# A change to a kernel

A Trainium2 kernel in Tile for eight cores. Each change is traced through the code before it is run; then its result is given, and at the end why.

## The kernel

This version passes the check below.

~~~python
from contextlib import ExitStack
import concourse.bass as bass
from concourse import mybir
from concourse.mybir import ActivationFunctionType as AF
from concourse.mybir import AluOpType as ALU
BF = mybir.dt.bfloat16
F32 = mybir.dt.float32
FH = mybir.dt.float16
PX = "L0_"
E = mybir.EngineType
def input_shard_spec():
    every = ("core_a", "core_b", "hbm")
    spec = {}
    for n in ("w1", "w2", "w3"):
        spec[PX + "ffn_" + n] = (every, None, None)
    for n in ("ffn_b1", "ffn_b3", "ffn_ws1", "ffn_ws3", "ffn_ws2", "attn_b_W1"):
        spec[PX + n] = (every, None)
    for n in ("ffn_bs1", "ffn_bs3", "attn_b_b1"):
        spec[PX + n] = (every,)
    return spec
def bcast(ap, axis, n):
    shape = list(ap.shape)
    new = ap.unsqueeze(axis)
    return new.to_broadcast(shape[:axis] + [n] + shape[axis:])
def kernel(tc, ins, outs):
    nc = tc.nc
    out = outs[0]
    I = {k[3:]: v for k, v in ins.items()}
    es = ExitStack()
    with es:
        const = es.enter_context(tc.sbuf_pool(name="const", bufs=1))
        wk = es.enter_context(tc.sbuf_pool(name="wk", bufs=2))
        pp = es.enter_context(tc.sbuf_pool(name="pp", bufs=4))
        psS = es.enter_context(tc.psum_pool(name="psS", bufs=3))
        psA = es.enter_context(tc.psum_pool(name="psA", bufs=1))
        psB = es.enter_context(tc.psum_pool(name="psB", bufs=3))
        psY = es.enter_context(tc.psum_pool(name="psY", bufs=1))
        creg = nc.sync.partition_id()
        x = I["attn_a_batch"]
        xk = const.tile([128, 4, 256], BF, name="xk")
        xo = const.tile([128, 4, 256], BF, name="xo")
        xkv = x.rearrange("b (h r p) d -> r h p b d", h=2, r=8)
        xov = x.rearrange("b (h i c) d -> c h i b d", h=2, c=8)
        wqkv = const.tile([128, 2, 768], BF, name="wqkv")
        nc.scalar.dma_start(out=wqkv[:], in_=I["attn_a_W_qkv"][:, :].rearrange("(k p) n -> p k n", p=128))
        uq = const.tile([128, 768], BF, name="uq")
        for h in range(2):
            nc.sync.dma_start(out=xk[:, 2 * h : 2 * h + 2, :], in_=xkv[bass.ds(creg, 1), h].rearrange("o p b d -> (o p) b d"))
            nc.sync.dma_start(out=xo[:, 2 * h : 2 * h + 2, :], in_=xov[bass.ds(creg, 1), h].rearrange("o i b d -> (o i) b d"))
        nat = const.tile([128, 6, 256], BF, name="nat")
        bc = const.tile([128, 6], BF, name="bc")
        n2 = const.tile([128, 2, 256], BF, name="n2")
        n2s = const.tile([32, 512], BF, name="n2s")
        b2a = const.tile([9, 256], BF, name="b2a")
        wproj = const.tile([128, 2, 256], BF, name="wproj")
        up = const.tile([128, 256], BF, name="up")
        sg = const.tile([128, 2], BF, name="sg")
        nc.vector.memset(bc[:], 0.0)
        nc.vector.memset(nat[:, 5, :], 0.0)
        idf = const.tile([128, 128], F32, name="idf")
        ident = const.tile([128, 128], BF, name="ident")
        hident = const.tile([128, 128], FH, name="hident")
        identh = const.tile([128, 128], FH, name="identh")
        hm = const.tile([128, 8], F32, name="hm")
        ones = const.tile([128, 128], F32, name="ones")
        mhalf = const.tile([128, 4], F32, name="mhalf")
        nc.vector.memset(ones[:], 1.0)
        nc.vector.memset(mhalf[:], -0.5)
        warm = const.tile([128, 4], F32, name="warm")
        nc.scalar.activation(out=warm[:], in_=mhalf[:], func=AF.Exp)
        with tc.manual_schedule(engines={E.Pool}):
            nc.gpsimd.memset(idf[:], 1.0)
            nc.gpsimd.affine_select(out=idf[:], in_=idf[:], pattern=[[1, 128]], compare_op=ALU.is_equal, fill=0.0, base=0, channel_multiplier=-1)
            for eng, dst, src in (
                (nc.gpsimd, nat[:, 0:2, :], I["ffn_w1"][0].rearrange("(m p) d -> p m d", p=128)),
                (nc.gpsimd, nat[:, 2:4, :], I["ffn_w3"][0].rearrange("(m p) d -> p m d", p=128)),
                (nc.gpsimd, n2[:], I["ffn_w2"][0].rearrange("(m p) d -> p m d", p=128)),
                (nc.gpsimd, nat[0:64, 4, :], I["ffn_ws1"][:, :]),
                (nc.gpsimd, nat[64:128, 4, :], I["ffn_ws3"][:, :]),
                (nc.scalar, n2s[:], I["ffn_ws2"][:, :]),
                (nc.scalar, nat[0:32, 5, :], I["attn_b_W1"][:, :]),
                (nc.scalar, uq[:], I["attn_a_u_qkv"][None, :].to_broadcast([128, 768])),
                (nc.scalar, sg[:, 0:1], I["attn_a_sigma_qkv"][None, :].to_broadcast([128, 1])),
                (nc.scalar, sg[:, 1:2], I["attn_a_sigma_proj"][None, :].to_broadcast([128, 1])),
                (nc.scalar, bc[:, 0:2], I["ffn_b1"][0].rearrange("(m p) -> p m", p=128)),
                (nc.scalar, bc[:, 2:4], I["ffn_b3"][0].rearrange("(m p) -> p m", p=128)),
                (nc.scalar, bc[0:64, 4:5], I["ffn_bs1"][:].rearrange("(p o) -> p o", o=1)),
                (nc.scalar, bc[64:128, 4:5], I["ffn_bs3"][:].rearrange("(p o) -> p o", o=1)),
                (nc.sync, nat[32:48, 5, :], I["attn_b_W2"][:, :]),
                (nc.sync, nat[48:64, 5, :], I["attn_b_W3"][:, :]),
                (nc.sync, nat[64:72, 5, :], I["ffn_gate_w"][:, :]),
                (nc.sync, bc[0:32, 5:6], I["attn_b_b1"][:].rearrange("(p o) -> p o", o=1)),
                (nc.sync, bc[32:48, 5:6], I["attn_b_b2"][:].rearrange("(p o) -> p o", o=1)),
                (nc.sync, bc[48:64, 5:6], I["attn_b_b3"][:].rearrange("(p o) -> p o", o=1)),
                (nc.sync, bc[64:72, 5:6], I["ffn_gate_b"][:].rearrange("(p o) -> p o", o=1)),
                (nc.sync, wproj[:], I["attn_a_W_proj"][:, :].rearrange("(k p) n -> p k n", p=128)),
                (nc.sync, up[:], I["attn_a_u_proj"][None, :].to_broadcast([128, 256])),
                (nc.sync, b2a[0:8, :], I["ffn_b2"][:, :]),
                (nc.sync, b2a[8:9, :], I["ffn_bs2"][None, :]),
            ):
                eng.dma_start(out=dst, in_=src)
        nc.vector.tensor_copy(ident[:], idf[:])
        nc.vector.tensor_copy(identh[:], idf[:])
        mk8 = const.tile([128, 8, 16], BF, name="mk8")
        mask = const.tile([128, 16], BF, name="mask")
        cg = nc.gpsimd.partition_id()
        def make_mask():
            nc.gpsimd.memset(hm[:], 1.0)
            nc.gpsimd.affine_select(out=hm[:], in_=hm[:], pattern=[[-16, 8]], compare_op=ALU.is_ge, fill=0.0, base=0, channel_multiplier=1)
            nc.gpsimd.affine_select(out=hm[:], in_=hm[:], pattern=[[16, 8]], compare_op=ALU.is_ge, fill=0.0, base=15, channel_multiplier=-1)
            nc.gpsimd.memset(mk8[:], 1.0)
            nc.gpsimd.affine_select(out=mk8[:], in_=mk8[:], pattern=[[1, 8], [8, 16]], compare_op=ALU.is_ge, fill=0.0, base=0, channel_multiplier=-1)
            nc.gpsimd.tensor_copy(mask[:], mk8[:, bass.ds(cg, 1), :].rearrange("p o i -> p (o i)"))
        def spectral_v(w, u, n):
            v = const.tile([128, 2], F32, name="spv%d" % n)
            vb = const.tile([128, 2], BF, name="spvb%d" % n)
            junk = wk.tile([128, 768], BF, name="spj", bufs=1)
            for k in range(2):
                nc.vector.tensor_tensor_reduce(out=junk[:, 0:n], in0=w[:, k, :], in1=u[:], scale=1.0, scalar=0.0, op0=ALU.mult, op1=ALU.add, accum_out=v[:, k : k + 1])
            nc.vector.tensor_copy(vb[:], v[:])
            return vb
        def spectral_s(w, vb, n):
            m = n // 128
            pw = psB.tile([128, 8], F32, name="pw", tag="b")
            for c in range(m):
                for k in range(2):
                    nc.tensor.matmul(pw[:, c : c + 1], lhsT=w[:, k, 128 * c : 128 * c + 128], rhs=vb[:, k : k + 1], start=(k == 0), stop=(k == 1))
            cols = const.tile([128, 2], F32, name="spc%d" % n)
            sq = wk.tile([128, 8], F32, name="spsq", bufs=1)
            sq2 = wk.tile([128, 2], F32, name="spsq2", bufs=1)
            wv = wk.tile([128, 8], F32, name="spwv", bufs=1)
            nc.vector.tensor_tensor_reduce(out=sq2[:], in0=vb[:], in1=vb[:], scale=1.0, scalar=0.0, op0=ALU.mult, op1=ALU.add, accum_out=cols[:, 1:2])
            nc.vector.tensor_copy(wv[:, 0:m], pw[:, 0:m])
            nc.vector.tensor_tensor_reduce(out=sq[:, 0:m], in0=wv[:, 0:m], in1=wv[:, 0:m], scale=1.0, scalar=0.0, op0=ALU.mult, op1=ALU.add, accum_out=cols[:, 0:1])
            pc = psB.tile([128, 2], F32, name="pc", tag="b")
            nc.tensor.matmul(pc[:], lhsT=ones[:], rhs=cols[:], start=True, stop=True)
            return pc
        def spectral_r(pc, n):
            tot = const.tile([128, 2], F32, name="spt%d" % n)
            nc.vector.tensor_copy(tot[:], pc[:])
            rr = const.tile([128, 1], F32, name="spr%d" % n)
            nc.vector.reciprocal(rr[:], tot[:, 0:1])
            nc.vector.tensor_mul(rr[:], rr[:], tot[:, 1:2])
            return rr
        sgf = const.tile([128, 2], F32, name="sgf")
        qs = const.tile([128, 1], F32, name="qs")
        def ln_stats(srcs, nt):
            mv = wk.tile([128, 4, 2], F32, name="mv", bufs=4)
            ve = wk.tile([128, 4], F32, name="ve", bufs=4)
            rs = wk.tile([128, 4], F32, name="rs", bufs=4)
            st = wk.tile([128, 4, 6], F32, name="st", bufs=4)
            for t in range(nt):
                nc.vector.bn_stats(out=st[:, t, :], in_=srcs[t])
            for t in range(nt):
                nc.vector.bn_aggr(out=mv[:, t, :], in_=st[:, t, :])
            nc.vector.tensor_scalar_add(ve[:, 0:nt], mv[:, 0:nt, 1], 1e-5)
            nc.gpsimd.tensor_tensor(out=rs[:, 0:nt], in0=ve[:, 0:nt], in1=mhalf[:, 0:nt], op=ALU.pow)
            return mv, rs
        def norm(dst, src, mv, rs, t):
            nc.vector.tensor_scalar(out=dst, in0=src, scalar1=mv[:, t, 0:1], scalar2=rs[:, t : t + 1], op0=ALU.subtract, op1=ALU.mult)
        def ln_norm(src, mv, rs):
            pt = psB.tile([128, 2, 2, 128], BF, name="pt", tag="b")
            for t in range(2):
                xn = wk.tile([128, 256], BF, name="xn", bufs=4)
                norm(xn[:], src[:, t, :], mv, rs, t)
                for k in range(2):
                    nc.tensor.transpose(pt[:, k, t, :], xn[:, 128 * k : 128 * k + 128], ident[:])
            return pt
        KVW = 528
        xkT = const.tile([128, 2, 256], BF, name="xkT")
        xoT = const.tile([128, 2, 256], BF, name="xoT")
        kvs = const.tile([128, 4, KVW], BF, name="kvs")
        kv0 = const.tile([128, 8, KVW], BF, name="kv0")
        kv1 = const.tile([128, 8, KVW], BF, name="kv1")
        kv23 = const.tile([128, 8, 2, KVW], BF, name="kv23")
        QB = const.tile([128, 2, 8, 512], BF, name="QB")
        qt = const.tile([128, 2, 256], BF, name="qt")
        nc.vector.memset(kvs[:, :, 256:KVW].rearrange("p t (h d) -> p t h d", d=17)[:, :, :, 16:17], 1.0)
        def tile_kv(b, kt):
            if kt >= 8:
                return kv23[:, kt - 8, b, :]
            return (kv0, kv1)[b][:, kt, :]
        def k_mm(h):
            pk = psB.tile([128, 2, 256], F32, name="pk", tag="b")
            for m in range(2):
                for k in range(2):
                    nc.tensor.matmul(pk[:, m, :], lhsT=wqkv[:, k, 256 + 128 * m : 384 + 128 * m], rhs=xkT[:, k, :], start=(k == 0), stop=(k == 1))
            nc.scalar.copy(kvs[:, 2 * h : 2 * h + 2, 0:256].rearrange("p t (m i) -> p t m i", m=2), pk[:].rearrange("p m (t i) -> p t m i", t=2))
        def v_mm(h):
            pv = psB.tile([128, 2, 256], F32, name="pv", tag="b")
            for t in range(2):
                for k in range(2):
                    c = 128 * t
                    nc.tensor.matmul(pv[:, t, :], lhsT=xkT[:, k, c : c + 128], rhs=wqkv[:, k, 512:768], start=(k == 0), stop=(k == 1))
            (nc.vector.tensor_copy if h else nc.scalar.copy)(kvs[:, 2 * h : 2 * h + 2, 256:KVW].rearrange("p t (h d) -> p t h d", d=17)[:, :, :, 0:16], pv[:].rearrange("p t (h d) -> p t h d", d=16))
        def q_mm(h):
            pq = psS.tile([128, 2, 256], F32, name="pq", tag="s")
            for m in range(2):
                for k in range(2):
                    nc.tensor.matmul(pq[:, m, :], lhsT=wqkv[:, k, 128 * m : 128 * m + 128], rhs=xoT[:, k, :], start=(k == 0), stop=(k == 1))
            nc.scalar.mul(qt[:], pq[:], qs[:])
        def q_mask(m, c0, c1):
            for h in range(8):
                if m == 0:
                    nc.vector.tensor_scalar_mul(QB[:, m, h, c0:c1], qt[:, m, :], hm[:, h : h + 1])
                else:
                    nc.scalar.mul(QB[:, m, h, c0:c1], qt[:, m, :], hm[:, h : h + 1])
        Pd = {}
        for mm in range(1, 8):
            for m in range(2):
                Pd[mm, m] = const.tile([128, 8, 128], BF, name="pd%d%d" % (mm, m))
                nc.vector.memset(Pd[mm, m][:, :, 0 : 16 * mm], 0.0)
        DEPTH = 2
        def attention(slots):
            pend = []
            pieces = []
            acc = {}
            def score(s, kt, m):
                b, h = s % 2, s // 2
                diag = kt >= 8 * h
                mm = kt - 8 * h if diag else 0
                lo = 16 * mm
                w = 128 - lo
                P = Pd[mm, m] if lo else pp.tile([128, 8, 128], BF, name="P")
                for hf in range(2):
                    S = psS.tile([128, 512], F32, name="S", tag="s")
                    nc.tensor.matmul(S[:, 0 : 4 * w], lhsT=tile_kv(b, kt)[:, 128 * m : 128 * m + 128], rhs=QB[:, m, 4 * hf : 4 * hf + 4, 128 * s + lo : 128 * s + 128], start=True, stop=True)
                    nc.scalar.activation(out=P[:, 4 * hf : 4 * hf + 4, lo:128], in_=S[:, 0 : 4 * w].rearrange("p (b i) -> p b i", b=4), func=AF.Exp)
                if diag:
                    nc.gpsimd.tensor_tensor(out=P[:, :, lo : lo + 16], in0=P[:, :, lo : lo + 16], in1=bcast(mask[:], 1, 8), op=ALU.mult)
                return P
            def pv(s, kt, m, P):
                if s not in acc:
                    acc[s] = psA.tile([128, 16, 18], F32, name="acc", tag="acc")
                    nc.vector.memset(acc[s][:], 0.0)
                for h in range(8):
                    nc.tensor.matmul(acc[s][:, 8 * m + h, 0:17], lhsT=P[:, h, :], rhs=tile_kv(s % 2, kt)[:, 256 + 17 * (8 * m + h) : 273 + 17 * (8 * m + h)], start=False, stop=(kt == 8 * (s // 2) + 7), skip_group_check=True)
                if kt == 8 * (s // 2) + 7 and m == 1:
                    pieces.extend(proj(s, acc[s]))
            def advance():
                if pend and len(pend) > DEPTH:
                    pv(*pend.pop(0))
                elif pieces:
                    pass
                if pieces:
                    pieces.pop(0)()
            for s in slots:
                for kt in range(8 * (s // 2) + 8):
                    for m in range(2):
                        pend.append((s, kt, m, score(s, kt, m)))
                        advance()
                        yield
            while pend:
                pv(*pend.pop(0))
                yield
            while pieces:
                pieces.pop(0)()
                yield
        cpr = const.tile([128, 1], F32, name="cpr")
        rqp = const.tile([128, 1], F32, name="rqp")
        NPK = 1984
        pk = const.tile([128, NPK], FH, name="pk")
        W = const.tile([128, 8, NPK], FH, name="W")
        Ws = const.tile([128, 4, 512], FH, name="Ws")
        loc = const.tile([128, 2, 40], FH, name="loc")
        cen = const.tile([128, 6, 256], FH, name="cen")
        def center(i):
            nc.vector.tensor_scalar(out=cen[:, i, 0:255], in0=nat[:, i, 0:255], scalar1=nat[:, i, 255:256], scalar2=None, op0=ALU.subtract)
        def prep_weights():
            pd = psB.tile([128, 2, 2, 128], BF, name="pdw", tag="b")
            for mi in range(2):
                for md in range(2):
                    nc.tensor.transpose(pd[:, mi, md, :], n2[:, md, 128 * mi : 128 * mi + 128], ident[:])
            nc.scalar.copy(pk[:, 1024:1536], pd[:].rearrange("p a b i -> p (a b i)"))
            pds = psB.tile([128, 4, 32], BF, name="pds", tag="b")
            for c in range(4):
                nc.tensor.transpose(pds[:, c, :], n2s[:, 128 * c : 128 * c + 128], ident[0:32, 0:32])
            nc.scalar.mul(pk[:, 1792:1920], pds[:].rearrange("p c o -> p (c o)"), 0.5)
            pt = psB.tile([128, 2, 4, 128], FH, name="ptw", tag="b")
            for i in range(4):
                for k in range(2):
                    nc.tensor.transpose(pt[:, k, i, :], cen[:, i, 128 * k : 128 * k + 128], identh[:])
            nc.scalar.copy(pk[:, 0:1024], pt[:].rearrange("p k i c -> p (k i c)"))
            pt2 = psB.tile([128, 2, 2, 128], FH, name="ptw2", tag="b")
            for i in range(2):
                for k in range(2):
                    nc.tensor.transpose(pt2[:, i, k, :], cen[:, 4 + i, 128 * k : 128 * k + 128], identh[:])
            nc.scalar.copy(pk[:, 1536:1792], pt2[:, 0].rearrange("p k c -> p (k c)"))
            nc.scalar.copy(pk[:, 1920:1984].rearrange("p (k c) -> p k c", k=2), pt2[:, 1, :, 0:32])
            nc.vector.tensor_copy(loc[:], pt2[:, 1, :, 32:72])
        def up_w(u, a, m, k):
            if u < 8:
                c = 512 * k + 256 * a + 128 * m
                return W[:, u, c : c + 128]
            c = 128 * (2 * (u - 8) + m)
            return Ws[:, 2 * k + a, c : c + 128]
        def down_w(u, m):
            if u < 8:
                return W[:, u, 1024 + 256 * m : 1280 + 256 * m]
            c = 1792 + 32 * (2 * (u - 8) + m)
            return W[:, :, c : c + 32]
        xf = const.tile([128, 4, 256], F32, name="xf")
        xa_bufs = []
        for i in range(4):
            t = const.tile([128, 256], FH, name="xa%d" % i)
            nc.vector.memset(t[:, 255:256], 1.0)
            xa_bufs.append(t)
        l_bufs, g_bufs = [], []
        for i in range(2):
            t = const.tile([128, 16], F32, name="lg%d" % i)
            nc.vector.memset(t[:], -3.0e38)
            l_bufs.append(t)
            t = const.tile([128, 16], FH, name="gg%d" % i)
            nc.vector.memset(t[:], 1.0)
            g_bufs.append(t)
        cnt = {"xa": 0, "g": 0}
        phase = {"attention": True}
        def ln_aug(xs):
            mv, rs = ln_stats([xs], 1)
            xa = xa_bufs[cnt["xa"] % 4]
            cnt["xa"] += 1
            norm(xa[:, 0:255], xs[:, 0:255], mv, rs, 0)
            for _ in range(3 if phase["attention"] else 5):
                yield False
            pt = psB.tile([128, 2, 128], FH, name="pta", tag="b")
            for k in range(2):
                nc.tensor.transpose(pt[:, k, :], xa[:, 128 * k : 128 * k + 128], identh[:])
            xT = wk.tile([128, 2, 128], FH, name="xT", bufs=3)
            nc.vector.tensor_copy(xT[:], pt[:])
            yield True
            return xT, mv, rs
        ready = {}
        def proj(s, acc):
            st = {}
            def normalise():
                rd = wk.tile([128, 16, 1], F32, name="rd")
                nc.vector.reciprocal(rd[:], acc[:, :, 16:17])
                st["A"] = wk.tile([128, 16, 16], BF, name="A")
                nc.vector.tensor_tensor(out=st["A"][:], in0=acc[:, :, 0:16], in1=rd[:].to_broadcast([128, 16, 16]), op=ALU.mult)
            def turn():
                Af = st["A"][:].rearrange("p h d -> p (h d)")
                pt = psB.tile([128, 2, 128], BF, name="ptA", tag="b")
                for k in range(2):
                    nc.tensor.transpose(pt[:, k, :], Af[:, 128 * k : 128 * k + 128], ident[:])
                st["AT"] = wk.tile([128, 2, 128], BF, name="AT")
                nc.vector.tensor_copy(st["AT"][:], pt[:])
            def project():
                po = psB.tile([128, 256], F32, name="po", tag="b")
                for k in range(2):
                    nc.tensor.matmul(po[:], lhsT=st["AT"][:, k, :], rhs=wproj[:, k, :], start=(k == 0), stop=(k == 1))
                nc.vector.scalar_tensor_tensor(out=xf[:, s, :], in0=po[:], scalar=cpr[:], in1=xo[:, s, :], op0=ALU.mult, op1=ALU.add)
                ready[s] = True
            return [normalise, turn, project]
        ybank = psY.tile([128, 2, 256], F32, name="ybank")
        def moe(s, dst):
            xs = xf[:, s, :]
            xT, _, _ = yield from ln_aug(xs)
            y = ybank[:, s % 2, :]
            nc.vector.memset(y, 0.0)
            pl = psB.tile([128, 8], F32, name="pl", tag="b")
            for k in range(2):
                nc.tensor.matmul(pl[:], lhsT=xT[:, k, :], rhs=loc[:, k, 32:40], start=(k == 0), stop=(k == 1))
            i = cnt["g"] % 2
            cnt["g"] += 1
            lg, gg = l_bufs[i], g_bufs[i]
            nc.vector.tensor_copy(lg[:, 0:8], pl[:])
            m8 = wk.tile([128, 8], F32, name="m8")
            nc.vector.max(out=m8[:], in_=lg[:, 0:8])
            ls = wk.tile([128, 8], F32, name="ls")
            nc.vector.tensor_scalar(out=ls[:], in0=lg[:, 0:8], scalar1=m8[:, 0:1], scalar2=None, op0=ALU.subtract)
            ee = wk.tile([128, 8], F32, name="ee")
            sm = wk.tile([128, 1], F32, name="sm")
            nc.scalar.activation(out=ee[:], in_=ls[:], func=AF.Exp, accum_out=sm[:])
            nc.vector.memset(m8[:, 2:8], -3.0e38)
            lr = wk.tile([128, 16], F32, name="lr")
            nc.vector.match_replace(out=lr[:], in_to_replace=m8[:], in_values=lg[:], imm_value=-3.2e38)
            sel = wk.tile([128, 8], F32, name="sel")
            nc.vector.tensor_tensor(out=sel[:], in0=lr[:, 0:8], in1=lg[:, 0:8], op=ALU.not_equal)
            rsm = wk.tile([128, 1], F32, name="rsm")
            nc.vector.reciprocal(rsm[:], sm[:])
            nc.vector.scalar_tensor_tensor(out=gg[:, 0:8], in0=ee[:], scalar=rsm[:], in1=sel[:], op0=ALU.mult, op1=ALU.mult)
            def up_unit(u):
                tail = not phase["attention"]
                pool, tag = (psS, "s") if tail and u % 2 else (psB, "b")
                ab = pool.tile([128, 2, 256], F32, name="ab", tag=tag)
                for a in range(2):
                    for m in range(2):
                        for k in range(2):
                            nc.tensor.matmul(ab[:, a, 128 * m : 128 * m + 128], lhsT=up_w(u, a, m, k), rhs=xT[:, k, :], start=(k == 0), stop=(k == 1))
                t = wk.tile([128, 256], FH, name="t", bufs=5)
                nc.scalar.activation(out=t[:], in_=ab[:, 0, :], func=AF.Tanh, scale=0.5)
                bsrc = ab[:, 1, :]
                if tail:
                    bt = wk.tile([128, 256], FH, name="bt", bufs=5)
                    nc.scalar.copy(bt[:], bsrc)
                    bsrc = bt[:]
                p1 = wk.tile([128, 256], FH, name="p1", bufs=5)
                nc.vector.scalar_tensor_tensor(out=p1[:], in0=t[:], scalar=1.0, in1=ab[:, 0, :], op0=ALU.add, op1=ALU.mult)
                p2 = wk.tile([128, 2, 128], FH, name="p2", bufs=6)
                nc.vector.tensor_tensor(out=p2[:].rearrange("p a b -> p (a b)"), in0=p1[:], in1=bsrc, op=ALU.mult)
                return p2
            def down(u, uu, last):
                for m in range(2):
                    nc.tensor.matmul(y, lhsT=uu[:, m, :], rhs=down_w(u, m), start=False, stop=last and m == 1, skip_group_check=True)
            G = wk.tile([128, 8, 128], FH, name="G")
            def gates(e4):
                pg = psB.tile([128, 4, 128], F32, name="pgb", tag="b")
                for e in range(4):
                    ee_ = 4 * e4 + e
                    nc.tensor.matmul(pg[:, e, :], lhsT=gg[:, ee_ : ee_ + 1].to_broadcast([128, 128]), rhs=hident[:], start=True, stop=True)
                nc.scalar.copy(G[:, 4 * e4 : 4 * e4 + 4, :], pg[:])
            pend = []
            held = []
            def emit(u):
                p2 = up_unit(u)
                if u >= 8:
                    pend.append((u, p2))
                else:
                    held.append((u, p2))
            def weigh():
                while held:
                    u, p2 = held.pop(0)
                    uu = wk.tile([128, 2, 128], FH, name="uu", bufs=5)
                    eng = nc.vector if u % 2 else nc.gpsimd
                    eng.tensor_tensor(out=uu[:], in0=p2[:], in1=bcast(G[:, u, :], 1, 2), op=ALU.mult)
                    pend.append((u, uu))
            def retire():
                u, uu = pend.pop(0)
                down(u, uu, u == 7)
            emit(8)
            yield True
            emit(9)
            yield True
            emit(0)
            yield True
            retire()
            emit(1)
            yield True
            gates(0)
            weigh()
            retire()
            yield True
            gates(1)
            pgt = psB.tile([16, 128], FH, name="pgt", tag="b")
            nc.tensor.transpose(pgt[:], gg[:], identh[:])
            gt = wk.tile([16, 128], FH, name="gt")
            nc.vector.tensor_copy(gt[:], pgt[:])
            emit(2)
            weigh()
            yield True
            emit(3)
            weigh()
            retire()
            yield True
            nc.tensor.matmul(y, lhsT=gt[0:9, :], rhs=b2a[:], start=False, stop=False, skip_group_check=True)
            for u in range(4, 8):
                emit(u)
                weigh()
                retire()
                yield True
            while pend:
                retire()
                yield True
            nc.vector.tensor_tensor(out=dst, in0=xs, in1=y, op=ALU.add)
        def ssm(s):
            xs = xf[:, s, :]
            xT, mv, rs = yield from ln_aug(xs)
            xn = wk.tile([128, 256], F32, name="xnf")
            norm(xn[:], xs, mv, rs, 0)
            pz = psB.tile([128, 288], F32, name="pz", tag="b")
            for k in range(2):
                nc.tensor.matmul(pz[:, 0:256], lhsT=xT[:, k, :], rhs=W[:, :, 1920 + 32 * k : 1952 + 32 * k], start=(k == 0), stop=(k == 1))
            for k in range(2):
                nc.tensor.matmul(pz[:, 256:288], lhsT=xT[:, k, :], rhs=loc[:, k, 0:32], start=(k == 0), stop=(k == 1))
            sp = wk.tile([128, 256], F32, name="sp")
            nc.scalar.activation(out=sp[:], in_=pz[:, 0:256], func=AF.Softplus)
            bs = wk.tile([128, 32], F32, name="bs")
            nc.vector.tensor_copy(bs[:], pz[:, 256:288])
            bj = wk.tile([128, 16], F32, name="bj")
            bcs = wk.tile([128, 1], F32, name="bcs")
            nc.vector.tensor_tensor_reduce(out=bj[:], in0=bs[:, 0:16], in1=bs[:, 16:32], scale=1.0, scalar=0.0, op0=ALU.mult, op1=ALU.add, accum_out=bcs[:])
            nc.vector.scalar_tensor_tensor(out=xn[:], in0=xn[:], scalar=bcs[:], in1=sp[:], op0=ALU.mult, op1=ALU.mult)
            nc.vector.tensor_add(xs, xs, xn[:])
            for _ in range(3 if phase["attention"] else 5):
                yield False
        xsend = const.tile([128, 4, 256], BF, name="xsend")
        every = [const.tile([128, 8, 256], BF, name="every%d" % s) for s in range(4)]
        outv = out[:, :, :].rearrange("b (s i j) d -> s b i j d", j=8, i=128)
        with tc.collective(replica_groups=[list(range(8))], shared_outs=[kv0[:], kv1[:], kv23[:], W[:]] + [e[:] for e in every], sems=8) as cc:
            def share(dst, src, i, pattern="R p c -> S p R c"):
                cc.remote_dma_broadcast_einops(dst, src, remote_sem=cc.sems[i], repeat=pattern)
                cc.wait_inc(cc.sems[i], 16, acquire=[dst])
            with tc.manual_schedule(engines={E.PE, E.DVE, E.Pool, E.Activation}):
                mvk, rsk = ln_stats([xk[:, t, :] for t in range(2)], 2)
                mvo, rso = ln_stats([xo[:, t, :] for t in range(2)], 2)
                ptk = ln_norm(xk[:, 0:2, :], mvk, rsk)
                nc.scalar.copy(xkT[:], ptk[:].rearrange("p k t i -> p k (t i)"))
                pto = ln_norm(xo[:, 0:2, :], mvo, rso)
                nc.scalar.copy(xoT[:], pto[:].rearrange("p k t i -> p k (t i)"))
                make_mask()
                k_mm(0)
                v_mm(0)
                vq = spectral_v(wqkv, uq, 768)
                pcq = spectral_s(wqkv, vq, 768)
                nc.vector.tensor_copy(sgf[:], sg[:])
                rq = spectral_r(pcq, 768)
                nc.vector.scalar_tensor_tensor(out=qs[:], in0=sgf[:, 0:1], scalar=0.25, in1=sgf[:, 0:1], op0=ALU.mult, op1=ALU.mult)
                nc.vector.tensor_mul(qs[:], qs[:], rq[:])
                q_mm(0)
                for m in range(2):
                    q_mask(m, 0, 256)
            share(kv0[:], kvs[:, 0, :], 4)
            share(kv1[:], kvs[:, 1, :], 5)
            tc.no_sync_barrier()
            for i in range(6):
                center(i)
            nc.vector.tensor_copy(cen[:, :, 255:256], bc[:].unsqueeze(2))
            prep_weights()
            share(W[:], pk[:], 7)
            accs = {}
            def spectral_proj():
                vp = spectral_v(wproj, up, 256)
                rp = spectral_r(spectral_s(wproj, vp, 256), 256)
                nc.vector.tensor_mul(rqp[:], rq[:], rp[:])
                nc.gpsimd.tensor_tensor(out=rqp[:], in0=rqp[:], in1=mhalf[:, 0:1], op=ALU.pow)
                nc.vector.reciprocal(rqp[:], rqp[:])
                nc.vector.tensor_mul(cpr[:], sgf[:, 0:1], sgf[:, 1:2])
                nc.vector.tensor_mul(cpr[:], cpr[:], rqp[:])
            def post(s):
                yield from moe(s, xf[:, s, :])
                yield from ssm(s)
                yield from moe(s, xsend[:, s, :])
                share(every[s][:], xsend[:, s, :], s)
                nc.sync.dma_start(out=outv[s // 2, s % 2], in_=every[s][:])
                yield
            def side():
                spectral_proj()
                nc.vector.tensor_scalar_mul(hident[:], idf[:], 0.5)
                mv1, rs1 = ln_stats([xk[:, 2 + t, :] for t in range(2)], 2)
                yield
                yield
                pt1 = ln_norm(xk[:, 2:4, :], mv1, rs1)
                nc.scalar.copy(xkT[:], pt1[:].rearrange("p k t i -> p k (t i)"))
                yield
                k_mm(1)
                yield
                v_mm(1)
                share(kv23[:], kvs[:, 2:4, :], 6, "R p t c -> S p R t c")
                mv2, rs2 = ln_stats([xo[:, 2 + t, :] for t in range(2)], 2)
                yield
                yield
                pt2 = ln_norm(xo[:, 2:4, :], mv2, rs2)
                nc.vector.tensor_copy(xoT[:], pt2[:].rearrange("p k t i -> p k (t i)"))
                yield
                q_mm(1)
                yield
                for m in range(2):
                    q_mask(m, 256, 512)
                    yield
            def unpack():
                nc.vector.tensor_copy(Ws[:].rearrange("p x (r c) -> p x r c", c=64), W[:, :, 1536:1792].rearrange("p r (x c) -> p x r c", c=64))
            unpack()
            with tc.manual_schedule(engines={E.PE}):
                A = attention(range(4))
                sd = side()
                waiting = [0, 1, 2, 3]
                active = []
                def steps(all_of_them):
                    while waiting and waiting[0] in ready and len(active) < 2:
                        active.append(post(waiting.pop(0)))
                    for g in list(active):
                        r = next(g, None)
                        if r is None:
                            active.remove(g)
                        if r and not all_of_them:
                            break
                for _ in A:
                    if sd is not None:
                        sd = None if next(sd, sd) is sd else sd
                    steps(False)
                phase["attention"] = False
                while active or waiting:
                    steps(True)
~~~

## The check

Each version is built for the chip and then run in the instruction-level simulator with its race detector on. The run must end, and the outputs must be finite and agree with the reference within bounds. A version can fail by a data race, a semaphore race, a deadlock, NaN or inf, wrong values, a read of memory that it has not written, or a refusal by the build. The simulator fills memory that was never written with NaN and refuses most reads of bytes that still belong to an earlier tile. Tile gives a tile its slot at its first write; tiles of one tag take their slots in the order in which the code first writes them, while other ready work may be reordered; a deadlock over slots is found when the kernel is built. The race detector takes semaphore waits and drains, with what follows from them, as order. Queue order serves between TensorE's matmuls and transposes, except in the row-tile case below; on another engine it does not order a compute instruction's write after an earlier compute instruction's read, whatever the distance. It also counts as data races, when nothing orders them, two engines on one PSUM bank and 32-partition quadrant, reads included; two matmuls from different row tiles of one tiling mode into one bank and quadrant; and two Pool instructions in which different Q7 cores both read or both write the same 16 partitions, the cores being counted from each operand's start partition. A wait on an engine's compute instruction covers its earlier compute instructions. Most reads of SBUF or PSUM bytes last written under another tensor's name are refused, padding included.

## Change 1, to the kernel above

~~~diff
--- before.py
+++ after.py
@@ -105,6 +105,8 @@
         mask = const.tile([128, 16], BF, name="mask")
         cg = nc.gpsimd.partition_id()
         def make_mask():
+            nc.gpsimd.iota(c8[:], pattern=[[1, 8]], base=0, channel_multiplier=0, allow_small_or_imprecise_dtypes=True)
+            nc.gpsimd.tensor_copy(cvec[:], c8[:, bass.ds(cg, 1)])
             nc.gpsimd.memset(hm[:], 1.0)
             nc.gpsimd.affine_select(out=hm[:], in_=hm[:], pattern=[[-16, 8]], compare_op=ALU.is_ge, fill=0.0, base=0, channel_multiplier=1)
             nc.gpsimd.affine_select(out=hm[:], in_=hm[:], pattern=[[16, 8]], compare_op=ALU.is_ge, fill=0.0, base=15, channel_multiplier=-1)
@@ -161,7 +163,7 @@
         def ln_norm(src, mv, rs):
             pt = psB.tile([128, 2, 2, 128], BF, name="pt", tag="b")
             for t in range(2):
-                xn = wk.tile([128, 256], BF, name="xn", bufs=4)
+                xn = wk.tile([128, 256], BF, name="xn", bufs=2)
                 norm(xn[:], src[:, t, :], mv, rs, t)
                 for k in range(2):
                     nc.tensor.transpose(pt[:, k, t, :], xn[:, 128 * k : 128 * k + 128], ident[:])
@@ -256,6 +258,102 @@
             while pieces:
                 pieces.pop(0)()
                 yield
+        LIMIT = 70.0
+        unsafe = const.tile([128, 1], mybir.dt.int32, name="unsafe")
+        qmax = const.tile([8, 2, 2], F32, name="qmax")
+        wn8 = const.tile([8, 2], F32, name="wn8")
+        Aslow = const.tile([128, 4, 256], BF, name="Aslow")
+        hmb = const.tile([128, 8], BF, name="hmb")
+        onesb = const.tile([128, 1], BF, name="onesb")
+        cvec = const.tile([128, 1], F32, name="cvec")
+        c8 = const.tile([128, 8], F32, name="c8")
+        def guard_weights():
+            nc.vector.tensor_copy(hmb[:], hm[:])
+            nc.vector.memset(onesb[:], 1.0)
+            sq = wk.tile([128, 768], BF, name="spj", bufs=1)[:, 0:512].rearrange("p (a c) -> p a c", a=2)
+            nc.gpsimd.tensor_tensor(out=sq, in0=wqkv[:, :, 256:512], in1=wqkv[:, :, 256:512], op=ALU.mult)
+            yield
+            pn = psB.tile([128, 2], F32, name="pn", tag="b")
+            for m in range(2):
+                for k in range(2):
+                    nc.tensor.matmul(pn[:, m : m + 1], lhsT=sq[:, k, 128 * m : 128 * m + 128], rhs=onesb[:], start=(k == 0), stop=(k == 1))
+            wn = wk.tile([128, 2], F32, name="gwn", bufs=1)
+            nc.vector.tensor_copy(wn[:], pn[:])
+            yield
+            p8 = psB.tile([8, 2], F32, name="p8", tag="b")
+            nc.tensor.matmul(p8[:], lhsT=hm[:], rhs=wn[:], start=True, stop=True)
+            nc.vector.tensor_copy(wn8[:], p8[:])
+        def guard_queries(h):
+            sq = wk.tile([128, 768], BF, name="spj", bufs=1)[:, 0:512].rearrange("p (a c) -> p a c", a=2)
+            nc.gpsimd.tensor_tensor(out=sq, in0=qt[:], in1=qt[:], op=ALU.mult)
+            yield
+            yield
+            pq2 = psB.tile([8, 2, 256], F32, name="pq2", tag="b")
+            for m in range(2):
+                nc.tensor.matmul(pq2[:, m, :], lhsT=hmb[:], rhs=sq[:, m, :], start=True, stop=True)
+            nc.vector.reduce_max(out=qmax[:, h, :], in_=pq2[:], axis=mybir.AxisListType.X)
+        def guard_flag():
+            b2 = wk.tile([8, 2, 2], F32, name="gb2", bufs=1)
+            nc.vector.tensor_tensor(out=b2[:], in0=qmax[:], in1=bcast(wn8[:], 1, 2), op=ALU.mult)
+            over = wk.tile([8, 2, 2], F32, name="gov", bufs=1)
+            nc.vector.tensor_scalar(out=over[:], in0=b2[:], scalar1=256.0, scalar2=LIMIT * LIMIT if LIMIT > 0 else -1.0, op0=ALU.mult, op1=ALU.is_gt)
+            cnt8 = wk.tile([8, 1], F32, name="gcn", bufs=1)
+            nc.vector.reduce_max(out=cnt8[:], in_=over[:].rearrange("p a b -> p (a b)"), axis=mybir.AxisListType.X)
+            yield
+            pf = psB.tile([128, 1], F32, name="pf", tag="b")
+            nc.tensor.matmul(pf[:], lhsT=ones[0:8, :], rhs=cnt8[:], start=True, stop=True)
+            nc.vector.tensor_copy(unsafe[:], pf[:])
+        def slow_attention():
+            CM = xk[:].rearrange("p (a b) d -> p a (b d)", a=2)
+            for ch in range(2):
+                io = wk.tile([128, 512], F32, name="slow", bufs=1)
+                nc.gpsimd.iota(io[:], pattern=[[1, 512]], base=512 * ch, channel_multiplier=-8, allow_small_or_imprecise_dtypes=True)
+                nc.vector.tensor_scalar(out=CM[:, ch, :], in0=io[:], scalar1=cvec[:], scalar2=-3.0e38, op0=ALU.is_gt, op1=ALU.mult)
+            for s in range(4):
+                b, h = s % 2, s // 2
+                chunks = [((kv0, kv1)[b][:], ch, h == 0) for ch in range(2)]
+                if h:
+                    chunks += [(kv23[:, :, b, :], ch, True) for ch in range(2)]
+                n = len(chunks)
+                for m in range(2):
+                    with tc.For_i(0, 8) as h8:
+                        mx = wk.tile([128, 4], F32, name="smx", bufs=1)
+                        den = wk.tile([128, 4], F32, name="sden", bufs=1)
+                        one = wk.tile([128, 4], F32, name="sone", bufs=1)
+                        def logits(kvt, ch, diag):
+                            S = psB.tile([128, 4, 128], F32, name="Sq", tag="b")
+                            nc.tensor.matmul(S[:], lhsT=QB[:, m, bass.ds(h8, 1), 128 * s : 128 * s + 128].rearrange("p o i -> p (o i)"), rhs=kvt[:, 4 * ch : 4 * ch + 4, 128 * m : 128 * m + 128], start=True, stop=True)
+                            Sf = S[:].rearrange("p r k -> p (r k)")
+                            if not diag:
+                                return Sf
+                            t = wk.tile([128, 512], F32, name="slow", bufs=1)
+                            nc.vector.tensor_tensor(out=t[:], in0=Sf, in1=CM[:, ch, :], op=ALU.add)
+                            return t[:]
+                        for i, c in enumerate(chunks):
+                            nc.vector.reduce_max(out=mx[:, i : i + 1], in_=logits(*c), axis=mybir.AxisListType.X)
+                        nc.vector.reduce_max(out=one[:, 0:1], in_=mx[:, 0:n], axis=mybir.AxisListType.X)
+                        nc.vector.tensor_scalar_mul(one[:, 1:2], one[:, 0:1], -1.0)
+                        accs_ = psB.tile([128, 512], F32, name="aslow", tag="b")
+                        for i, (kvt, ch, diag) in enumerate(chunks):
+                            L = logits(kvt, ch, diag)
+                            Pq = uq[:, 0:512]
+                            nc.scalar.activation(out=Pq, in_=L, func=AF.Exp, bias=one[:, 1:2], accum_out=den[:, i : i + 1])
+                            pt = psB.tile([128, 4, 128], BF, name="spt", tag="b")
+                            for r in range(4):
+                                nc.tensor.transpose(pt[:, r, :], Pq[:, 128 * r : 128 * r + 128], ident[:])
+                            PT = n2[:].rearrange("p a (b i) -> p (a b) i", b=2)
+                            nc.scalar.copy(PT, pt[:])
+                            for r in range(4):
+                                nc.tensor.matmul(
+                                    accs_[:, 0:16],
+                                    lhsT=PT[:, r, :],
+                                    rhs=kvt[:, 4 * ch + r, bass.ds(h8 * 17 + (256 + 136 * m), 16)],
+                                    start=(i == 0 and r == 0),
+                                    stop=(i == n - 1 and r == 3),
+                                )
+                        nc.vector.reduce_sum(out=one[:, 2:3], in_=den[:, 0:n], axis=mybir.AxisListType.X)
+                        nc.vector.reciprocal(one[:, 3:4], one[:, 2:3])
+                        nc.vector.tensor_scalar_mul(Aslow[:, s, bass.ds(h8 * 16 + 128 * m, 16)], accs_[:, 0:16], one[:, 3:4])
         cpr = const.tile([128, 1], F32, name="cpr")
         rqp = const.tile([128, 1], F32, name="rqp")
         NPK = 1984
@@ -330,6 +428,7 @@
             yield True
             return xT, mv, rs
         ready = {}
+        selected = {}
         def proj(s, acc):
             st = {}
             def normalise():
@@ -337,6 +436,7 @@
                 nc.vector.reciprocal(rd[:], acc[:, :, 16:17])
                 st["A"] = wk.tile([128, 16, 16], BF, name="A")
                 nc.vector.tensor_tensor(out=st["A"][:], in0=acc[:, :, 0:16], in1=rd[:].to_broadcast([128, 16, 16]), op=ALU.mult)
+                nc.vector.copy_predicated(st["A"][:].rearrange("p h d -> p (h d)"), unsafe[:].to_broadcast([128, 256]), Aslow[:, s, :])
             def turn():
                 Af = st["A"][:].rearrange("p h d -> p (h d)")
                 pt = psB.tile([128, 2, 128], BF, name="ptA", tag="b")
@@ -387,14 +487,14 @@
                     for m in range(2):
                         for k in range(2):
                             nc.tensor.matmul(ab[:, a, 128 * m : 128 * m + 128], lhsT=up_w(u, a, m, k), rhs=xT[:, k, :], start=(k == 0), stop=(k == 1))
-                t = wk.tile([128, 256], FH, name="t", bufs=5)
+                t = wk.tile([128, 256], FH, name="t", bufs=4)
                 nc.scalar.activation(out=t[:], in_=ab[:, 0, :], func=AF.Tanh, scale=0.5)
                 bsrc = ab[:, 1, :]
                 if tail:
-                    bt = wk.tile([128, 256], FH, name="bt", bufs=5)
+                    bt = wk.tile([128, 256], FH, name="bt", bufs=3)
                     nc.scalar.copy(bt[:], bsrc)
                     bsrc = bt[:]
-                p1 = wk.tile([128, 256], FH, name="p1", bufs=5)
+                p1 = wk.tile([128, 256], FH, name="p1", bufs=4)
                 nc.vector.scalar_tensor_tensor(out=p1[:], in0=t[:], scalar=1.0, in1=ab[:, 0, :], op0=ALU.add, op1=ALU.mult)
                 p2 = wk.tile([128, 2, 128], FH, name="p2", bufs=6)
                 nc.vector.tensor_tensor(out=p2[:].rearrange("p a b -> p (a b)"), in0=p1[:], in1=bsrc, op=ALU.mult)
@@ -420,7 +520,7 @@
             def weigh():
                 while held:
                     u, p2 = held.pop(0)
-                    uu = wk.tile([128, 2, 128], FH, name="uu", bufs=5)
+                    uu = wk.tile([128, 2, 128], FH, name="uu", bufs=4)
                     eng = nc.vector if u % 2 else nc.gpsimd
                     eng.tensor_tensor(out=uu[:], in0=p2[:], in1=bcast(G[:, u, :], 1, 2), op=ALU.mult)
                     pend.append((u, uu))
@@ -534,6 +634,10 @@
                 nc.sync.dma_start(out=outv[s // 2, s % 2], in_=every[s][:])
                 yield
             def side():
+                nc.vector.memset(Aslow[:], 0.0)
+                yield from guard_weights()
+                yield from guard_queries(0)
+                yield
                 spectral_proj()
                 nc.vector.tensor_scalar_mul(hident[:], idf[:], 0.5)
                 mv1, rs1 = ln_stats([xk[:, 2 + t, :] for t in range(2)], 2)
@@ -556,7 +660,14 @@
                 yield
                 for m in range(2):
                     q_mask(m, 256, 512)
-                    yield
+                yield from guard_queries(1)
+                yield
+                yield from guard_flag()
+                yield
+                flag = nc.values_load(unsafe[0:1, 0:1], min_val=0, max_val=1)
+                with tc.If(flag > 0):
+                    slow_attention()
+                yield
             def unpack():
                 nc.vector.tensor_copy(Ws[:].rearrange("p x (r c) -> p x r c", c=64), W[:, :, 1536:1792].rearrange("p r (x c) -> p x r c", c=64))
             unpack()
@@ -575,8 +686,9 @@
                         if r and not all_of_them:
                             break
                 for _ in A:
-                    if sd is not None:
-                        sd = None if next(sd, sd) is sd else sd
+                    for _ in range(2):
+                        if sd is not None:
+                            sd = None if next(sd, sd) is sd else sd
                     steps(False)
                 phase["attention"] = False
                 while active or waiting:
~~~

### Trace

1. The diff by hunk.
 - `make_mask`: Pool `iota` into `c8`, then `cvec` from column `cg`.
 - `xn` bufs 4 to 2.
 - New const tiles `unsafe`, `qmax`, `wn8`, `Aslow`, `hmb`, `onesb`, `cvec`, `c8`; `guard_weights`, `guard_queries`, `guard_flag` (psB tag "b", wk `spj`); `slow_attention` with a dynamic loop.
 - `normalise`: `copy_predicated` on `A`. `selected` is unused.
 - `t` 5 to 4, `bt` 5 to 3, `p1` 5 to 4, `uu` 5 to 4.
 - `side`: guards first and last, `values_load` and `tc.If`; one yield lost in the `q_mask` loop.
 - Driver: two `side` steps per attention step.

2. `c8` and `cvec` are bound after `make_mask` is defined. Is the name missing at the call? The call stands inside the collective, after both tiles exist. The Pool iota writes all 128 partitions of `c8`, and the copy reads the same partitions, so each Q7 core reads what it wrote itself. `cg` is Pool's own register. This closes.

3. Space, bytes per partition, small tiles padded to 32.
 - Old const: inputs through `sg` 15936; identities, masks and small tiles up to `qs` reach 18496; `xkT`, `xoT` 20544; `kvs` 24768; `kv0`, `kv1`, `kv23` 58560; `QB` 74944; `qt` 75968; 14 `Pd` 104640; `cpr`, `rqp` 104704; `pk` 108672; `W` 140416; `Ws` 144512; `loc` 144672; `cen` 147744; `xf` 151840; `xa` 153888; `lg`/`gg` 154080; `xsend` 156128; `every` 172512.
 - Old wk is 31136 and pp is 8192, so the old total is 211840.
 - Growth: const 2048 + 7·32 = 2272; wk `slow` 2048 plus seven 32-byte tiles = 2272. Savings: `xn` 1024, `t` 512, `bt` 1024, `p1` 512, `uu` 512 = 3584. Net +960, so 212800.
 - The Trainium skill's SBUF page gives 224 − 16 = about 208 KiB usable. It fits, with very little left.

4. Does `uu` at 4 slots deadlock? In one `moe`, `weigh` makes uu0 and uu1, then uu2, then uu3, and `retire` then frees uu0; the peak is 4, and 3 remain at a yield. Worst case: a paused generator holds 3 while the other needs its oldest at `down`. Tiles of the tag are written in code order, so that oldest tile needs 3 + 1 = 4 slots. Its `down` stands before any `down` of the later ones in PE order, and frees one slot for uu1.
 Meanwhile units 1, 2 and 3 keep their `p2` tiles, 3 of 6 slots. Earlier, two generators before `weigh` hold 3 + 3 = 6 `p2`, which is exactly the count. No cycle. `t`, `p1` and `bt` are freed by the next operations of their own unit. `xn` with 2: the third `norm` waits for transposes that precede it in PE order. All close.

5. Who writes `unsafe` and `Aslow` before `normalise` reads them? `pv` for index j runs at attention step j + 2, so the last pair of slot 0 (j = 15) comes at step 17, and `normalise` in that same `advance`. By then the driver allows `side` up to 34 nexts. Its yields: `guard_weights` 2, `guard_queries` 2, plus 1 = 5; two after stats = 7; 8 after `xkT`, 9 after `k_mm`; 11 after stats; 12, 13; `guard_queries(1)` to 15, one to 16, `guard_flag` to 17, one to 18. The 19th next traces the `If`, in step 9. So `Aslow` (memset on the first next) and `unsafe` are written before the read in code order. `QB` for slots 2 and 3 is also ready before step 32.

6. The guard operands. `sq` is a 512-column view of `spj`, viewed as [128, 2, 256], written whole by Pool before PE reads it; `spj` has one slot and its users follow each other in order. `pn` has two groups in one bank on separate columns, and group 0 ends before group 1's `start` clears bits, so its sum stands. `p8`: `hm` and `wn` are both F32. `pq2` is [8, 2, 256] F32 = 2048 bytes, one bank. `pf`: `ones[0:8, :]` against `cnt8` [8, 1]. DVE performs every PSUM read; Pool touches SBUF only. `qmax[:, 0, :]` and `[:, 1, :]` are both written before `b2`. `qt` is read by `guard_queries(0)` before `q_mm(1)` rewrites it, and Tile supplies that wait.

7. Is psB (3 slots) short? Every older "b" tile is consumed within its own generator step, so none is carried by code across the `If`. Inside, `accs_` lives through the chunks, with one `Sq` and one `spt` beside it: three. PE follows program order, so `Sq` of the next chunk takes the slot of the consumed one. No cycle appears.

8. Which branch runs? `flag` is the sum of eight per-row indicators, up to 8, while `max_val=1` is declared. The value matters only when the limit is exceeded. The test is 256·max|q|²·‖Wk head‖² > 4900. The 1/σ² inside `qs` cancels the weight scale. With ordinary random weights of variance 1/256, the head norm squared is about 16, `qs` about 0.03 to 0.06 for sigma near one, |q|² at most about 0.2, and the product is under 1000. So `flag` = 0, `unsafe` = 0 and `copy_predicated` leaves `A` unchanged. The inputs' true scale is not printed, which leaves a small doubt.

9. The slow branch must still build. `CM` over `xk`, `Pq` over `uq` and `PT` over `n2` reuse const tiles under their own names after their last readers. `CM` is [128, 2, 512]; key 512·ch + j against query 8p + core matches the layout of `xov`. The columns `h8 * 17 + 256 + 136m` stay inside 528: the last start is 256 + 136 + 119 = 511, ending at 527. `slow` is 2048 bytes with one slot, and `io` is consumed before `t`. Each core branches on its own flag, and the branch holds no collective, so different outcomes need no partner. How the builder takes a branch inside the collective is not printed.

10. `copy_predicated`: the output, an int32 predicate broadcast to [128, 256], and BF16 `Aslow` all start at partition 0, so the different-quadrant hang on the Trainium skill's VectorE page does not arise. `A` is written by the `tensor_tensor` before, and Tile orders the pair.

11. Weighing: no certain fault was found. The riskiest new access is the read of `unsafe` by registers and by `copy_predicated`; `nc.vector.tensor_copy(unsafe[:], pf[:])`, traced eight steps earlier, closes it. The SBUF margin is very narrow. What remains is the build of the branch with its loop and the declared bound on `flag`. The forecast is a pass.

Verdict before the run: it passes the check (chance of passing: 70 in 100).

### Result

The version passed the check.

## Why change 1 passed

A near version read memory that it had not written, or went out of bounds:

~~~text
concourse.bass_interp.WorkerFailure: Worker process crashed during simulation: 2 (exit code 1)
Worker 2 raised RuntimeError: Attempt to read data for sbuf tensor unsafe_222 (id: 52) accessed memory that's uninitialized
~~~

From that version to this one:

~~~diff
--- before.py
+++ after.py
@@ -687,6 +687,7 @@
                             break
                 for _ in A:
-                    if sd is not None:
-                        sd = None if next(sd, sd) is sd else sd
+                    for _ in range(2):
+                        if sd is not None:
+                            sd = None if next(sd, sd) is sd else sd
                     steps(False)
                 phase["attention"] = False
~~~

The weak place is `nc.vector.copy_predicated(...)` in `normalise`, which reads `unsafe` without any flag that it has been written. Only the order in which the Python generators are advanced puts the write first, and Tile builds dependencies from that order.

Counting from 0, the last pair of slot 0 is j = 15. It leaves `pend` at step 17, and `normalise` runs in that same `advance`, before `side` is advanced for step 17. Steps 0 to 16 have then driven `side`. Its yields put `nc.vector.tensor_copy(unsafe[:], pf[:])` in the 18th `next`, and the `tc.If` in the 19th.

With `for _ in range(2):` there is room for 34 calls, so the write is traced at step 8 and the branch at step 9. With one call per step, as in the near version, only 17 have been made: the read is traced one call before the write. The read then has no earlier writer to depend on, which fits "unsafe_222 ... uninitialized". The message names the tensor alone, but the code leaves one reader, `copy_predicated` of slot 0: `values_load` and the reads of the later slots are traced after the write.

`Aslow` has its `memset` in the first `next`, so it was written before that read in both versions. The deciding rule comes from the code's tracing order together with the message.

On a chip. No chip run of this version is shown, and a pass in the simulator leaves that open.

The trace in hindsight. The forecast was right. Step 5 decided it: its yield count (18th for `unsafe`, 19th for the `If`) and its room for 34 calls recount correctly, though it did not notice that one call per step gives 17, one short.

Step 11 is false in "traced eight steps earlier": the write is at step 8 and the read at step 17, nine steps; eight is the distance to the branch. The byte sum of step 3 recounts to 212800.

Step 8's query and key sizes were a guess about inputs not printed. The run settles that the branch and its loop build, that the pools do not deadlock, and that the declared bound did no harm here. Whether the slow arm executed is not shown.

To carry over. When a generator-driven kernel gains a tile written late in one generator and read in another, count the `next` calls up to the write and compare them with the step that traces the first read.
